# A change to a kernel

A Trainium2 kernel in raw Bass. Each change is traced through the code before it is run; then its result is given, and at the end why.

## The inputs

From the reference program:

~~~python
kernel_name = 'mk_gnn_preln_d2_gnn_r8_0da2e2'
~~~

The reference program's inputs, by name, type and shape:

~~~text
x: float32 [12500, 32]
src: int32 [200000]
dst: int32 [200000]
edge_attr_3: float32 [200000, 3]
L0_gnn_stn1_w: float32 [125, 1, 64]
L0_gnn_stn1_b: float32 [64]
L0_gnn_stn2_w: float32 [125, 64, 64]
L0_gnn_stn2_b: float32 [64]
L0_gnn_stn3_w: float32 [64, 64]
L0_gnn_stn3_b: float32 [64]
L0_gnn_stn4_w: float32 [64, 3]
L0_gnn_stn4_b: float32 [3]
L0_gnn_conv_w: float32 [125, 32, 32]
L0_gnn_conv_b: float32 [32]
L1_gnn_W_gat: float32 [32, 128]
L1_gnn_attn_l: float32 [4, 32]
L1_gnn_attn_r: float32 [4, 32]
L1_gnn_W_ih: float32 [96, 128]
L1_gnn_W_hh: float32 [96, 32]
L1_gnn_b_ih: float32 [96]
L1_gnn_b_hh: float32 [96]
~~~

## The kernel

This version passes the check below. Parts that the changes do not touch are left out, as marked.

~~~python
from contextlib import ExitStack
import concourse.bass as bass
from concourse import mybir
F32 = mybir.dt.float32
BF16 = mybir.dt.bfloat16
I32 = mybir.dt.int32
U32 = mybir.dt.uint32
ALU = mybir.AluOpType
ACT = mybir.ActivationFunctionType
X = mybir.AxisListType.X
P = 128
N = 12500
E = 200000
NB = -(-N // P)
NP = NB * P
NT = 1568
EP = P * NT
LAST = E - (P - 1) * NT
G = 8
# ... lines 20 to 26 left out
FEAT = 32
HID = 64
# ... lines 29 to 36 left out
TAIL = BROWS
# ... lines 38 to 48 left out
RING = 4
SET = 7
# ... lines 51 to 105 left out
def layer_norm_relu(dve, chain, act_turn, act_done, turn, out, x, tmp, stat):
# ... lines 107 to 115 left out
    dve.wait_ge(act_done, turn)
# ... lines 117 to 183 left out
def count_and_prefix(nc, c, d, sem):
# ... lines 185 to 189 left out
    with nc.Block() as block, ExitStack() as ctx:
# ... lines 191 to 197 left out
        follow, corner = sb("cnt_follow", [P, P]), sb("cnt_corner", [P, P])
# ... lines 199 to 215 left out
        def _(dve):
# ... lines 217 to 237 left out
            with dve.Fori(0, NG // 2) as i:
                for u in range(2):
                    dve.wait_ge(free, i * 2 + u + 1)
                    at = bass.ds((i * 2 + u) * G, G)
                    dve.tensor_tensor(lo_hot[:, u, :, :], bc(c.ramp_bf[:, :].unsqueeze(1), [P, G, P]),
                                      bc(c.src_lo[:, at].unsqueeze(2), [P, G, P]), ALU.is_equal).then_inc(made, 1)
                    dve.tensor_tensor(hi_hot[:, u, :, :], bc(c.ramp_bf[:, 0:NB].unsqueeze(1), [P, G, NB]),
                                      bc(c.src_hi[:, at].unsqueeze(2), [P, G, NB]), ALU.is_equal).then_inc(made, 1)
# ... lines 246 to 249 left out
            for k in range(0, NB, SET):
                at = slice(k, k + SET)
# ... lines 252 to 327 left out
        def _(pe):
# ... lines 329 to 335 left out
            def sums(k, cnt):
                pe.matmul(total[:, k * P:k * P + NB], c.ones[:, :], cnt, start=True, stop=True)
                pe.matmul(within[:, k * P:k * P + NB], c.after[:, :], cnt, start=True, stop=True).then_inc(counted, 1)
# ... lines 339 to 354 left out
            pe.transpose(turned[0:1, 2 * P:3 * P], most[:, :], c.ident[:, :]).then_inc(counted, 1)
# ... lines 356 to 363 left out
def sort_edges(nc, c, d, sem):
# ... lines 365 to 380 left out
    with nc.Block() as block, ExitStack() as ctx:
# ... lines 382 to 386 left out
        earlier = sb("rk_earlier", [P, 2, P])
        in_tile, before = sb("rk_in_tile", [P, 2, G]), sb("rk_before", [P, 2, G])
# ... lines 389 to 394 left out
        rows = ps("rk_rows_ps", [P, 2, G, P])
# ... lines 396 to 398 left out
        def _(dve):
            def hots(g, u):
                at = bass.ds(g * G, G)
                dve.tensor_tensor(lo_hot[:, u, :, :], bc(c.ramp_bf[:, :].unsqueeze(1), [P, G, P]),
                                  bc(c.src_lo[:, at].unsqueeze(2), [P, G, P]), ALU.is_equal).then_inc(hots_made, 1)
                dve.tensor_tensor(hi_hot[:, u, :, :], bc(c.ramp_bf[:, 0:NB].unsqueeze(1), [P, G, NB]),
                                  bc(c.src_hi[:, at].unsqueeze(2), [P, G, NB]), ALU.is_equal).then_inc(hots_made, 1)
            dve.memset(tail[:, :, :], -1.0).then_inc(tail_made, 1)
            dve.memset(blank[:, :, :], 0.0).then_inc(blank_made, 1)
            dve.memset(earlier[:, 0, :], 1.0).then_inc(earlier_made, 1)
            dve.tensor_copy(earlier[:, 1, :], c.before[:, :]).then_inc(earlier_made, 1)
# ... lines 410 to 413 left out
            with dve.Fori(0, NG // 2) as i:
                for u in range(2):
# ... lines 416 to 420 left out
                    for j in range(G):
# ... lines 422 to 427 left out
                        dve.tensor_tensor_reduce(junk_l[:, u, j, :], look[:, j % 2, 0:NB], hi_hot[:, u, j, :], 1.0, 0.0,
                                                 ALU.mult, ALU.add, before[:, u, j:j + 1]).then_inc(sums, 1)
# ... lines 430 to 445 left out
        def _(pe):
            def turn(g, u):
                pe.wait_ge(hots_made, g * 2 + 2)
                if not (isinstance(g, int) and g == 0):
                    pe.wait_ge(lo_ready, g * 4)
                for j in range(G):
                    last = pe.transpose(lo_ps[:, j, :], lo_hot[:, u, j, :], c.ident_bf[:, :])
                last.then_inc(turned, 1)
# ... lines 454 to 461 left out
            pe.matmul(run[:, 0:NB], c.ident[:, :], c.base[:, 0, :], start=True, stop=True).then_inc(updated, 1)
# ... lines 463 to 483 left out
        def _(act):
            def take_cols(g, u):
                act.activation(cols[:, u, :], c.src[:, bass.ds(g * G, G)], ACT.Copy).then_inc(cols_made, 1)
            def take_lo(u, q):
                act.activation(lo_t[:, u, 2 * q:2 * q + 2, :], lo_ps[:, 2 * q:2 * q + 2, :], ACT.Copy)\
# ... lines 489 to 491 left out
            act.activation(table[:, 0, :], run[:, 0:NB], ACT.Copy).then_inc(table_ready, 1)
# ... lines 493 to 495 left out
            with act.Fori(0, NG // 2) as i:
                for u in range(2):
# ... lines 498 to 501 left out
                    act.activation(rec[:, u, :, :], c.rec[:, bass.ds(g * G, G), :], ACT.Copy).then_inc(rec_ready, 1)
                    for k in range(G // 2):
                        act.wait_ge(updated, g * (G // 2) + k + 2)
                        act.activation(table[:, (k + 1) % 2, :], run[:, 0:NB], ACT.Copy).then_inc(table_ready, 1)
# ... lines 506 to 511 left out
        def _(pool):
            pool.wait_ge(tail_made, 1)
            for u in range(2):
                at = EP + u * (TAIL // 2)
                pool.dma_start(d.rec[at:at + TAIL // 2, :].rearrange("(p t) w -> p (t w)", p=P), tail[:, u, :])\
                    .then_inc(scattered[u], 16)
            with pool.Fori(0, NG // 2) as i:
# ... lines 519 to 529 left out
def block_loop(eng, passes, body, before=None, end=None):
    n = eng.value_load(passes, min_val=1, max_val=EP // BROWS + 1)
    with eng.Fori(0, n) as o:
        if before is not None:
            before(o)
        with eng.Fori(0, NB // 2) as h:
            for u in range(2):
                body(h * 2 + u, o * (NB // 2) + h, u)
        if end is not None:
            end(o)
class Offsets:
# ... lines 541 to 550 left out
    def step(self, dve, o):
# ... lines 552 to 556 left out
def hat_sides(act, c, pos, hat, sides, bend, bent, count, ready):
    for j, knot, scale in ((0, 0, -4.0), (4, 1, 4.0)):
        act.activation(hat[:, :, :, j], pos, ACT.Relu, bias=c.knots[:, knot:knot + 1], scale=scale)
    for k, knot, scale in ((0, 2, -4.0), (1, 3, 4.0)):
        act.activation(sides[:, :, :, k], pos, ACT.Relu, bias=c.knots[:, knot:knot + 1], scale=scale)
    act.activation(bend, pos, ACT.Abs, bias=c.knots[:, 3:4], scale=4.0).then_inc(bent, 1)
    act.wait_ge(bent, count)
    act.activation(hat[:, :, :, 2], bend, ACT.Relu, bias=c.knots[:, 0:1], scale=-1.0).then_inc(ready, 1)
def conv_of_ones(nc, c, d, sem, conv_out):
# ... lines 566 to 573 left out
    added = sem("c1_added")
# ... lines 575 to 582 left out
    with nc.Block() as block, ExitStack() as ctx:
# ... lines 584 to 593 left out
        wsb = sb("c1_w", [K, HID])
# ... lines 595 to 598 left out
        def _(sp):
# ... lines 600 to 603 left out
            def body(b, pair, u):
                sp.wait_ge(summed, pair * 2 + u + 1)
                sp.wait_ge(copied, (pair * 2 + u) * 2 + 2)
                off = sp.value_load(offsets.now[0:1, bass.ds(b, 1)], min_val=0, max_val=EP)
                sp.dma_start(rin[:, u, :, :], d.rec[bass.ds(off, BROWS), :].rearrange("(p t) w -> p t w", t=BT))\
                    .then_inc(loaded[u], 16)
            block_loop(sp, c.block_passes[:, 0:1], body, before=next_pass)
        @block.vector
        def _(dve):
            dve.memset(conv_out, 0.0).then_inc(cleared, 1)
# ... lines 614 to 616 left out
            dve.sem_inc(added, 2)
            def body(b, pair, u):
                item = pair * 2 + u
                def after_step(n):
                    dve.wait_ge(seq, item * steps + n)
                def make_mark(t):
                    w = slice(t, t + half)
                    dve.tensor_tensor(mark[:, u, w, :], bc(rel[:, w].unsqueeze(2), [P, half, P]),
                                      bc(c.ramp[:, :].unsqueeze(1), [P, half, P]), ALU.is_equal).then_inc(mark_made, 1)
                def make_basis(t):
                    w = slice(t, t + half)
                    dve.tensor_tensor(basis[:, u, w, :, :],
                                      bc(plane[:, u, w, :, :].rearrange("p t a b -> p t (a b)").unsqueeze(3),
                                         [P, half, 25, 5]),
                                      bc(hat[:, u, w, 2, :].unsqueeze(2), [P, half, 25, 5]), ALU.mult)\
                        .then_inc(basis_made, 1)
                dve.wait_ge(summed, item + 1)
                dve.wait_ge(loaded[u], pair * 16 + 16)
                dve.tensor_scalar(rel[:, :], rin[:, u, :, 0], c.first[:, bass.ds(b, 1)], None, ALU.subtract)\
                    .then_inc(seq, 1)
                after_step(1)
                make_mark(0)
                dve.wait_ge(sides_made, item + 1)
                for k in range(2):
                    dve.scalar_tensor_tensor(hat[:, u, :, :, 1 + 2 * k], hat[:, u, :, :, 4 * k], -2.0, sides[:, u, :, :, k],
                                             ALU.mult, ALU.add).then_inc(hats_made, 1)
                dve.wait_ge(hats_made, item * 2 + 2)
                dve.tensor_tensor(plane[:, u, :, :, :], bc(hat[:, u, :, 0, :].unsqueeze(3), [P, BT, 5, 5]),
                                  bc(hat[:, u, :, 1, :].unsqueeze(2), [P, BT, 5, 5]), ALU.mult).then_inc(seq, 1)
                make_mark(half)
                after_step(2)
                make_basis(0)
                make_basis(half)
                dve.wait_ge(mark_made, item * 2 + 2)
                dve.sem_inc(seq, 1)
            def next_pass(o):
                dve.wait_ge(kept, o * (NB * 16) + (NB * 16 + 32))
                offsets.step(dve, o)
            block_loop(dve, c.block_passes[:, 0:1], body, end=next_pass)
        @block.tensor
        def _(pe):
            pe.wait_ge(weight_loaded, 16)
            pe.matmul(back[0][0:1, 0:1], c.zeros[:, 0:1], c.zeros[:, 0:1], start=True, stop=True).then_inc(summed, 2)
            def mix(b, item, u):
                pe.wait_ge(added, item + 1)
                pe.matmul(back[u][:, 0:HID], c.ident[:, :],
                          conv_out[:, bass.ds(b, 1), :].rearrange("p b o -> p (b o)"), start=True, stop=False)
                pe.wait_ge(sums_taken, item + 3)
                pe.matmul(back[u][:, 0:HID], sums[:, u, :], wsb[:, :], start=False, stop=True).then_inc(mixed, 1)
            def body(b, pair, u):
                item = pair * 2 + u
                pe.wait_ge(sums_taken, item + 1)
                for t in range(BT):
                    if t % half == 0:
                        pe.wait_ge(mark_made, item * 2 + t // half + 1)
                        pe.wait_ge(basis_made, item * 2 + t // half + 1)
                    last = pe.matmul(acc[u][:, 0:P], basis[:, u, t, :, :].rearrange("p a b -> p (a b)"), mark[:, u, t, :],
                                     start=(t == 0), stop=(t == BT - 1))
                last.then_inc(summed, 1)
                if u == 1:
                    mix(b - 1, item - 1, 0)
                    mix(b, item, 1)
            block_loop(pe, c.block_passes[:, 0:1], body)
        @block.scalar
        def _(act):
# ... lines 682 to 687 left out
            def take(b, item, u):
                act.wait_ge(mixed, item + 1)
                act.activation(conv_out[:, bass.ds(b, 1), :].rearrange("p b o -> p (b o)"), back[u][:, 0:HID], ACT.Copy)\
                    .then_inc(added, 1)
            def prepare(b, pair, u):
# ... lines 693 to 695 left out
                act.activation(keep[:, u, :, 0:1], rin[:, u, :, 0:1], ACT.Copy).then_inc(copied, 1)
                act.activation(keep[:, u, :, 1:4], rin[:, u, :, 2:5], ACT.Copy).then_inc(copied, 1)
                hat_sides(act, c, rin[:, u, :, 2:5], hat[:, u, :, :, :], sides[:, u, :, :, :], bend[:, u, :, :], bent,
                          item + 1, sides_made)
            def store(b, pair, u):
# ... lines 701 to 705 left out
                off = act.value_load(offsets.now[0:1, bass.ds(b, 1)], min_val=0, max_val=EP)
                act.dma_start(d.rows[bass.ds(off, BROWS), HID:HID + KEEP].rearrange("(p t) w -> p t w", t=BT),
                              keep[:, u, :, :]).then_inc(kept, 16)
            def take_sums(item, u):
                act.wait_ge(summed, item + 3)
                act.activation(sums[:, u, :], acc[u][:, 0:P], ACT.Copy).then_inc(sums_taken, 1)
            n = act.value_load(c.block_passes[:, 0:1], min_val=1, max_val=EP // BROWS + 1)
            with act.Fori(0, n) as o:
# ... lines 714 to 716 left out
                with act.Fori(0, NB // 2 - 1) as h:
# ... lines 718 to 731 left out
def flow_conv(nc, c, d, sem, name, turn, table, width, feats, outs, weight, conv_out, moved):
    first_word = HID - width
    words = width + (KEEP if moved is None else 4)
    src_word = width
    gathered = c.gathered[turn]
    stored = c.stored[turn]
# ... lines 738 to 750 left out
    added = sem(f"{name}_added")
    weight_loaded = sem(f"{name}_weight")
    need_ready = sem(f"{name}_need_ready")
    cleared = sem(f"{name}_cleared")
    pieces = GW2 // 2
    slot = SLOT_OF[turn]
    tiles = RING * slot
    turns, slots = NT // tiles, NT // slot
    loads = 16 * (GW2 if moved is None else GW2 + 1)
# ... lines 760 to 765 stand in the diff
        b_pe_turn, b_act_turn = sem("mt_pe_turn"), sem("mt_act_turn")
        b_mixed, b_low, b_opened, b_deep, b_moved, b_rowed, b_stored, b_clear = (
            sem(f"mt_{x}") for x in ("mixed", "low", "opened", "deep", "moved", "rowed", "stored", "clear"))
    with nc.Block() as block, ExitStack() as ctx:
        sb, ps, _ = allocators(nc, ctx)
        ring = sb(f"{name}_ring", [P, RING, slot, width])
        at = sb(f"{name}_at", [P, 2, RING, slot], U32)
# ... lines 773 to 788 left out
        if moved is None:
            bias2 = sb("mt_bias2", [P, HID])
            w3, b3, b3_neg = sb("mt_w3", [HID, HID]), sb("mt_b3", [HID, 1]), sb("mt_b3_neg", [HID, 1])
            w4, b4 = sb("mt_w4", [HID, 3]), sb("mt_b4", [1, 3])
            v1, under1, over1, fall1, hid2 = (sb(f"mt_{n}", [P, HID]) for n in ("v1", "under1", "over1", "fall1", "hid2"))
            hid2_t, under2, over2, fall2, hid3 = (sb(f"mt_{n}", [HID, P]) for n in ("hid2_t", "under2", "over2", "fall2",
                                                                                 "hid3"))
            row, step = sb("mt_row", [P, 36]), sb("mt_step", [P, 4])
            turn_ps, deep_ps = ps("mt_turn_ps", [P, 512]), ps("mt_deep_ps", [P, 512])
        if moved is not None:
# ... lines 799 to 804 left out
        def _(pool):
            rows_v = d.rows[0:EP, first_word:HID].rearrange("(t p) w -> p t w", p=P)
            def take_places(t, h):
                pool.tensor_copy(at[:, h, :, :].rearrange("p u g -> p (u g)"), c.dst_at[:, bass.ds(t * tiles, tiles)])\
                    .then_inc(at_made, 1)
            def gather_slot(h, u):
                for j in range(slot):
                    pool.indirect_dma_start(
                        out=ring[:, u, j, :], out_offset=None, in_=table,
                        in_offset=bass.IndirectOffsetOnAxis(ap=at[:, h, u, j:j + 1], axis=0)).then_inc(gathered[u], 16)
            def store_slot(t, u):
                pool.wait_ge(gathered[u], t * (16 * slot) + 16 * slot)
                pool.sem_inc(pool_turn, 1)
                pool.dma_start(rows_v[:, bass.ds(t * tiles + u * slot, slot), :], ring[:, u, :, :]).then_inc(stored[u], 16)
# ... lines 819 to 834 left out
            with pool.Fori(0, (turns - 1) // 2 - (1 if turns % 2 else 0)) as i:
# ... lines 836 to 844 left out
        def _(sp):
            offsets.load(sp)
            if moved is None:
                sp.dma_start(bias2[:, :], broadcast_row(d.stn2_b, HID)).then_inc(b_loaded, 16)
                sp.dma_start(w3[:, :], d.stn3_w).then_inc(b_loaded, 16)
                sp.dma_start(b3[:, :], d.stn3_b.rearrange("(o a) -> o a", a=1)).then_inc(b_loaded, 16)
                sp.dma_start(w4[:, :], d.stn4_w).then_inc(b_loaded, 16)
                sp.dma_start(b4[:, :], d.stn4_b.rearrange("(a o) -> a o", a=1)).then_inc(b_loaded, 16)
            sp.dma_start(wsb[:, :, :], weight).then_inc(weight_loaded, 16)
            def load_windows(o, b):
                landed = sp.value_load(need[0:1, bass.ds(b, 1)], min_val=1, max_val=slots)
                sp.wait_ge(done, landed)
                sp.sem_inc(sp_turn, 1)
                for q in range(2):
                    sp.wait_ge(spread_made, (o * NB + b) * (2 * pieces) + (q + 1) * pieces)
                    for half in range(2):
                        _, offs = nc.values_load_multi_w_load_instructions(
                            offsets.now[0:1, bass.ds(b * NW + (q * 2 + half) * G, G)], engines=(sp.engine,),
                            min_val=0, max_val=EP,
                            skip_runtime_bounds_check_because="prefix sums of EP counts, kept under EP by a pass's step")
                        for w in range(G):
                            sp.dma_start(rin[:, q, half * G + w, :],
                                         d.rows[bass.ds(offs[w], P), first_word:first_word + words])\
                                .then_inc(loaded[q], 16)
                    if moved is not None:
                        sp.dma_start(trow[:, q, :, :].rearrange("p n k -> p (n k)"),
                                     bc(moved[bass.ds(b * P + q * GW2 * WN, GW2 * WN), :]
# ... lines 872 to 874 left out
            with sp.Fori(0, n) as o:
# ... lines 876 to 878 left out
                sp.wait_ge(spread_made, o * (NB * 2 * pieces) + 2 * pieces)
                sp.sem_inc(sp_turn, 1)
                with sp.Fori(0, NB) as b:
                    load_windows(o, b)
        @block.vector
        def _(dve):
            dve.memset(conv_out, 0.0).then_inc(cleared, 1)
            dve.tensor_copy(need[:, :], c.need[:, turn, :]).then_inc(need_ready, 1)
            dve.wait_ge(cleared, 1)
            dve.sem_inc(added, 1)
            dve.sem_inc(spread_made, 2 * pieces)
            if moved is None:
                dve.memset(row[:, :], 0.0).then_inc(b_clear, 1)
# ... lines 892 to 914 stand in the diff
                    dve.wait_ge(seq, m * steps + n)
                def make_spread(*ks):
                    for k in ks:
                        w = slice(k * 2, k * 2 + 2)
                        dve.tensor_tensor(spread[:, q, w, :, :], bc(mark[:, q, w, :].unsqueeze(2), [P, 2, feats, WN]),
# ... lines 920 to 927 stand in the diff
                                      ALU.is_equal).then_inc(seq, 1)
                def make_plane(h):
                    dve.tensor_tensor(plane[:, q, :, :, :], bc(h[:, :, 0, :].unsqueeze(3), [P, GW2, 5, 5]),
                                      bc(h[:, :, 1, :].unsqueeze(2), [P, GW2, 5, 5]), ALU.mult).then_inc(seq, 1)
                def make_basis(h):
                    for w in (slice(0, G), slice(G, GW2)):
                        dve.tensor_tensor(basis[:, q, w, :, :],
                                          bc(plane[:, q, w, :, :].rearrange("p g a b -> p g (a b)").unsqueeze(3),
                                             [P, G, 25, 5]),
                                          bc(h[:, w, 2, :].unsqueeze(2), [P, G, 25, 5]), ALU.mult)\
                            .then_inc(basis_made, 1)
                        if w.start == 0:
# ... lines 940 to 945 stand in the diff
                    h = rin[:, q, :, src_word + 4:src_word + 19].rearrange("p w (k j) -> p w k j", j=5)
                    make_plane(h)
                    after_step(1)
                    make_mark()
                    after_step(2)
                    make_basis(h)
                    after_step(3)
                    make_spread(*range(pieces))
# ... lines 954 to 960 left out
                dve.tensor_tensor(tsel[:, :, :, :].rearrange("p g r k -> p (g r) k"),
                                  bc(mark[:, q, :, :].rearrange("p g r -> p (g r)").unsqueeze(2), [P, GW2 * WN, 3]),
                                  trow[:, q, :, 0:3], ALU.mult).then_inc(seq, 1)
# ... lines 964 to 976 left out
                dve.scalar_tensor_tensor(hat[:, q, :, :, 1::2].rearrange("p g k j -> p (g k) j"),
                                         hat[:, q, :, :, 0::4].rearrange("p g k j -> p (g k) j"), -2.0,
                                         sides[:, q, :, :, :].rearrange("p g k j -> p (g k) j"),
                                         ALU.mult, ALU.add).then_inc(seq, 1)
                make_spread(6)
                after_step(8)
                make_plane(hat[:, q, :, :, :])
                make_spread(7)
                after_step(9)
# ... lines 986 to 998 stand in the diff
        @block.tensor
# ... lines 1000 to 1024 stand in the diff
                pe.sem_inc(b_moved, 1)
            def body(b, item, q):
                m = item * 2 + q
                for w in range(GW2):
                    pp = q * pieces + w // 2
                    if w % G == 0:
                        pe.wait_ge(basis_made, m * 2 + w // G + 1)
                    if w % 2 == 0:
                        pe.wait_ge(spread_made, (m + 2) * pieces + w // 2 + 1)
                        pe.wait_ge(taken, item * (2 * pieces) + pp + 1)
                    last = pe.matmul(acc[pp % BANKS][:, (w % 2) * WN * feats:(w % 2 + 1) * WN * feats],
                                     basis[:, q, w, :, :].rearrange("p a b -> p (a b)"),
# ... lines 1037 to 1044 stand in the diff
                for i in range(each):
                    for k in range(strips):
                        f = k * each + i
                        last = pe.matmul(mix[k * outs:(k + 1) * outs, 0:P], wsb[:, f, :], sums[:, f, :],
                                         start=(i == 0), stop=(i == each - 1))
                last.then_inc(mixed, 1)
                pe.wait_ge(added, item + 1)
                pe.matmul(back[:, 0:outs], c.ident[:, :],
                          conv_out[:, bass.ds(b, 1), :].rearrange("p b o -> p (b o)"), start=True, stop=False)
                pe.wait_ge(mixed_taken, item + 1)
                pe.matmul(back[:, 0:outs], mix_sb[0:strips * outs, :], stack, start=False, stop=True)\
# ... lines 1056 to 1104 stand in the diff
                act.sem_inc(b_copied, 1)
                act.sem_inc(b_opened, 1)
                act.sem_inc(b_rowed, 1)
                act.sem_inc(b_stored, 32)
            n = act.value_load(c.passes[0], min_val=1, max_val=EP // P)
            with act.Fori(0, n) as o:
                def take_sums(b, q):
                    item = o * NB + b
                    for pp in range(q * pieces, (q + 1) * pieces):
                        act.wait_ge(summed, item * (2 * pieces) + 2 * pieces + pp + 1)
                        act.activation(
# ... lines 1116 to 1123 stand in the diff
                    act.activation(mix_sb[0:strips * outs, :], mix[0:strips * outs, 0:P], ACT.Copy)\
                        .then_inc(mixed_taken, 1)
                    act.wait_ge(turned, item + 1)
                    act.activation(conv_out[:, bass.ds(b, 1), :].rearrange("p b o -> p (b o)"), back[:, 0:outs],
                                   ACT.Copy).then_inc(added, 1)
                def make_sides(b, q):
                    if moved is not None:
                        m = (o * NB + b) * 2 + q
                        act.wait_ge(placed, m + 1)
                        hat_sides(act, c, pos[:, q, :, :], hat[:, q, :, :, :], sides[:, q, :, :, :], bend[:, :, :], bent,
                                  m + 1, sides_made)
                def block_of(b):
                    make_sides(b, 1)
                    take_sums(b, 0)
                    if not (isinstance(b, int) and b == NB - 1):
# ... lines 1139 to 1153 stand in the diff
def broadcast_row(row, n):
    return bc(row.rearrange("(a n) -> a n", a=1), [P, n])
def elu(dve, chain, act_turn, act_done, turn, v, low):
    chain(dve.tensor_scalar(low, v, 0.0, None, ALU.min))
    dve.sem_inc(act_turn, 1)
    dve.wait_ge(act_done, turn)
    chain(dve.scalar_tensor_tensor(v, v, 0.0, low, ALU.max, ALU.add))
    chain(dve.tensor_scalar(v, v, -1.0, None, ALU.add))
def conv_to_hidden(nc, c, d, sem, name, hid, bias_dram, table):
    loaded, chain_sem = sem(f"{name}_loaded"), sem(f"{name}_chain")
    low_ready, exp_ready, stored, made = (sem(f"{name}_{x}") for x in ("low", "exp", "stored", "made"))
    with nc.Block() as block, ExitStack() as ctx:
        sb, _, _ = allocators(nc, ctx)
        low = sb(f"{name}_low_sb", [P, NB, HID])
        bias = sb(f"{name}_bias", [P, HID])
        @block.sync
        def _(sp):
            sp.dma_start(bias[:, :], broadcast_row(bias_dram, HID)).then_inc(loaded, 16)
            if table is not None:
                sp.wait_ge(made, 1)
                sp.dma_start(node_view(table, HID), hid).then_inc(stored, 16)
                sp.wait_ge(stored, 16)
        @block.scalar
        def _(act):
            act.wait_ge(low_ready, 1)
            act.activation(low[:, :, :], low[:, :, :], ACT.Exp).then_inc(exp_ready, 1)
        @block.vector
        def _(dve):
            chain = Chain(dve, chain_sem)
            chain(dve.tensor_scalar(c.rdeg[:, :], c.deg[:, :], 1.0, None, ALU.max))
            chain(dve.reciprocal(c.rdeg[:, :], c.rdeg[:, :]))
            chain(dve.tensor_tensor(hid, hid, bc(c.rdeg[:, :].unsqueeze(2), [P, NB, HID]), ALU.mult))
            dve.wait_ge(loaded, 16)
            chain(dve.tensor_tensor(hid, hid, bc(bias[:, :].unsqueeze(1), [P, NB, HID]), ALU.add))
            elu(dve, chain, low_ready, exp_ready, 1, hid, low[:, :, :])
            dve.sem_inc(made, 1)
def second_norm(nc, c, d, sem):
# ... lines 1191 to 1195 left out
    with nc.Block() as block, ExitStack() as ctx:
        sb, ps, _ = allocators(nc, ctx)
        bias = sb("n2_bias", [P, FEAT])
# ... lines 1199 to 1207 left out
        def _(sp):
            sp.dma_start(bias[:, :], broadcast_row(d.conv_b, FEAT)).then_inc(loaded, 16)
# ... lines 1210 to 1217 left out
        def _(act):
            act.wait_ge(var_ready, 1)
            act.activation(stat[:, 2, :], stat[:, 1, :], ACT.Sqrt).then_inc(std_ready, 1)
            for s in range(NB // SET):
# ... lines 1222 to 1224 left out
                act.activation(h_t[:, :], turned_ps[:, 0:cols], ACT.Copy).then_inc(copied, 1)
        @block.tensor
        def _(pe):
            pe.wait_ge(normed, 1)
            for s in range(NB // SET):
                if s:
                    pe.wait_ge(copied, s)
                for j in range(SET):
                    last = pe.transpose(turned_ps[:, j * P:(j + 1) * P], c.h[:, s * SET + j, :], c.ident[:, :])
# ... lines 1234 to 1242 left out
        def _(dve):
            chain = Chain(dve, chain_sem)
            dve.wait_ge(loaded, 64)
            chain(dve.tensor_tensor(c.sum3[:, :, :], c.sum3[:, :, :], bc(c.rdeg[:, :].unsqueeze(2), [P, NB, FEAT]),
                                    ALU.mult))
            chain(dve.tensor_tensor(c.sum3[:, :, :], c.sum3[:, :, :], bc(bias[:, :].unsqueeze(1), [P, NB, FEAT]),
# ... lines 1249 to 1251 left out
            for k in range(2):
                chain(dve.tensor_tensor(prod[:, k, :], wg[:, :], attn[:, k, :], ALU.mult))
# ... lines 1254 to 1264 left out
def attention_flow(nc, c, d, sem, out):
# ... lines 1266 to 1270 left out
    prod_made, summed, added = (sem(f"at_{x}") for x in ("prod_made", "summed", "added"))
# ... lines 1272 to 1282 left out
    with nc.Block() as block, ExitStack() as ctx:
# ... lines 1284 to 1300 left out
        bias = sb("gr_bias", [FEAT + 1, 2, H3])
        wg, wg_t, both = sb("gr_wg", [P, P]), sb("gr_wg_t", [P, P]), sb("gr_both", [P, P])
# ... lines 1303 to 1311 left out
        def _(sp):
            key_v = d.src_key[0:EP, :].rearrange("(s p j) w -> s p (j w)", p=P, j=AT_SLOT)
            rows_v = d.rows4[0:EP, :].rearrange("(s p j) w -> s p (j w)", p=P, j=AT_SLOT)
            def load_places(s, u):
                sp.dma_start(place[:, u, :].bitcast(F32), key_v[bass.ds(s, 1), :, :].rearrange("s p j -> (s p) j"))\
# ... lines 1317 to 1322 left out
            sp.dma_start(bias[FEAT:FEAT + 1, 0, :], d.b_ih.rearrange("(a f) -> a f", a=1)).then_inc(loaded, 16)
            sp.dma_start(bias[FEAT:FEAT + 1, 1, :], d.b_hh.rearrange("(a f) -> a f", a=1)).then_inc(loaded, 16)
            sp.wait_ge(wg_cleared, 1)
            for h in range(HEADS):
                at = slice(h * FEAT, (h + 1) * FEAT)
                sp.dma_start(wg[at, at], d.W_gat[:, at]).then_inc(wg_loaded, 16)
            n = sp.value_load(c.run_passes[0:1, 0:1], min_val=1, max_val=EP // RUN + 1)
            with sp.Fori(0, n) as o:
                sp.wait_ge(pass_begun, o + 1)
                sp.sem_inc(sp_turn, 1)
                with sp.Fori(0, AT_TURNS - 1) as t:
                    for u in range(AT_RING):
                        sp.wait_ge(gathered[u], t * (16 * AT_SLOT) + 16 * AT_SLOT)
                        sp.sem_inc(sp_turn, 1)
                        sp.dma_start(rows_v[bass.ds(t * AT_RING + u, 1), :, :].rearrange("s p w -> (s p) w"),
# ... lines 1338 to 1355 left out
        def _(pool):
# ... lines 1357 to 1380 left out
            with pool.Fori(0, n) as o:
# ... lines 1382 to 1385 left out
                with pool.Fori(0, lead) as t:
                    gather_turn(o, t)
                with pool.Fori(0, rest) as i:
                    gather_turn(o, i + lead)
                    load_runs(o, i, i + cover)
                with pool.Fori(rest, NB // 2) as i:
# ... lines 1392 to 1406 left out
        def _(dve):
# ... lines 1408 to 1428 left out
            chain(dve.tensor_tensor(whh_t[FEAT:FEAT + 1, 0:2 * FEAT], bias[FEAT:FEAT + 1, 0, 0:2 * FEAT],
                                    bias[FEAT:FEAT + 1, 1, 0:2 * FEAT], ALU.add))
            chain(dve.tensor_copy(whh_t[FEAT:FEAT + 1, 2 * FEAT:H3], bias[FEAT:FEAT + 1, 0, 2 * FEAT:H3]))
# ... lines 1432 to 1437 left out
            def scale(i, item):
                pair = bass.ds(i * 2, 2)
                dve.wait_ge(added, item * 2 + (NB + 2))
                dve.wait_ge(turned, item + 1)
                dve.tensor_copy(hs[:, :, :], c.h[:, pair, :]).then_inc(gate_seq, 1)
                dve.tensor_scalar(rden[:, :, :], c.acc[:, pair, P:P + HEADS], 1e-30, None, ALU.max).then_inc(gate_seq, 1)
                dve.wait_ge(gate_seq, item * gate_steps + 2)
                dve.reciprocal(rden[:, :, :], rden[:, :, :]).then_inc(gate_seq, 1)
                dve.wait_ge(gate_seq, item * gate_steps + 3)
                for v in range(2):
                    last = dve.tensor_tensor(xs[:, v, :, :],
                                             c.acc[:, bass.ds(i * 2 + v, 1), 0:P].rearrange("p b (h f) -> p (b h) f", h=HEADS),
                                             bc(rden[:, v, :].unsqueeze(2), [P, HEADS, FEAT]), ALU.mult)
                    if v == 0:
                        last.then_inc(gate_seq, 1)
                last.then_inc(scaled, 1)
            def gate(i, item):
# ... lines 1455 to 1457 left out
                dve.tensor_tensor(gap[:, :, :], g_ps[:, :, H3:P], rz[:, :, 0:FEAT], ALU.mult).then_inc(gate_seq, 1)
# ... lines 1459 to 1463 left out
                dve.tensor_tensor(gap[:, :, :], gap[:, :, :], rz[:, :, FEAT:2 * FEAT], ALU.mult).then_inc(gate_seq, 1)
# ... lines 1465 to 1474 left out
            def body(b, item, v):
# ... lines 1476 to 1487 left out
                dve.scalar_tensor_tensor(s, s, SLOPE, s, ALU.mult, ALU.max).then_inc(seq, 1)
# ... lines 1489 to 1502 left out
                dve.wait_ge(added, item + 1)
                den = c.acc[:, bass.ds(b, 1), P:P + HEADS].rearrange("p b h -> p (b h)")
                dve.tensor_tensor(den, den, weight[:, v, RUN, :], ALU.mult).then_inc(seq, 1)
# ... lines 1506 to 1520 left out
                dve.wait_ge(added, item + (NB - 1))
# ... lines 1522 to 1524 left out
            with dve.Fori(0, n) as o:
                dve.wait_ge(pass_begun, o + 1)
                dve.sem_inc(dve_turn, 1)
                def attend(i):
                    for v in range(2):
                        dve.wait_ge(run_loaded[v], i * 16 + 16)
                    dve.tensor_copy(run_at[:, :], runs[:, bass.ds(i * 2 + 2, 2)]).then_inc(run_at_made, 1)
# ... lines 1532 to 1549 left out
        def _(act):
            act.sem_inc(added, NB)
            def weigh(item, v):
                act.wait_ge(exp_ready, item * 2 + 2)
                act.activation(weight[:, v, :, :], weight[:, v, :, :], ACT.Exp).then_inc(exp_done, 1)
            def take(b, item, v):
                act.wait_ge(summed, item + 3)
                act.activation(c.acc[:, bass.ds(b, 1), 0:P].rearrange("p b f -> p (b f)"), sums[:, v, :], ACT.Copy)\
                    .then_inc(added, 1)
            def lift(item):
                act.wait_ge(turned, item + 2)
                act.activation(x_t[:, :, :].rearrange("p v n -> p (v n)"), x_ps[:, 0:2 * P], ACT.Copy)
                act.activation(h_t[0:FEAT, :, :].rearrange("p v n -> p (v n)"), h_ps[:, 0:2 * P], ACT.Copy).then_inc(copied, 1)
            def open_gates(item):
# ... lines 1564 to 1568 left out
                act.activation(decay[:, :, :], low[:, :, :], ACT.Exp).then_inc(decayed, 1)
# ... lines 1570 to 1585 left out
        def _(pe):
# ... lines 1587 to 1591 left out
            pe.transpose(w_ps[0:FEAT, P:P + H3], whh[:, :], c.ident[0:H3, 0:H3]).then_inc(w_turned, 1)
# ... lines 1593 to 1629 left out
    d.hid_table, d.feat_table, d.move = dram("hid_table", [NP, HID]), dram("feat_table", [NP, 36]), dram("move", [NP, 4])
    d.rows = dram("rows", [EP + TAIL, RWORDS])
# ... lines 1632 to 1650 left out
        c.ident, c.before, c.after = sb("ident", [P, P]), sb("before", [P, P]), sb("after", [P, P])
        c.stack2, c.stack4 = sb("stack2", [P, P // 2]), sb("stack4", [P, P // 4])
        c.ones, c.zeros = sb("ones", [P, P]), sb("zeros", [P, P], BF16)
        c.x, c.h = sb("x_sb", [P, NB, FEAT]), sb("h", [P, NB, FEAT])
        c.deg, c.rdeg = sb("deg", [P, NB]), sb("rdeg", [P, NB])
# ... lines 1656 to 1702 left out
~~~

## The check

Each version is built for the chip and then run in the instruction-level simulator with its race detector on. The run must end, and the outputs must be finite and agree with the reference within bounds. A version can fail by a data race, a semaphore race, a deadlock, NaN or inf, wrong values, a read of memory that it has not written, or a refusal by the build. The simulator fills memory that was never written with NaN and refuses most reads of bytes that still belong to an earlier tile.

## Change 1, to the kernel above

~~~diff
--- before.py
+++ after.py
@@ -760,6 +760,10 @@
     steps = 4 if moved is None else 9
     placed, bent, sides_made = sem(f"{name}_placed"), sem(f"{name}_bent"), sem(f"{name}_sides_made")
     pair = 2 * WN * feats
+    head = 3 if moved is None else 1
+    def earlier(f, b, item, n):
+        if moved is None and not (isinstance(b, int) and b < n):
+            f(b - n, item - n)
     if moved is None:
         b_loaded, b_neg, b_scaled, b_bent, b_lifted, b_hidden, b_turned, b_copied = (
             sem(f"mt_{x}") for x in ("loaded", "neg", "scaled", "bent", "lifted", "hidden", "turned", "copied"))
@@ -892,23 +896,20 @@
                 dve.memset(step[:, :], 0.0).then_inc(b_clear, 1)
                 dve.wait_ge(b_loaded, 16 * 5)
                 dve.tensor_scalar(b3_neg[:, :], b3[:, :], -1.0, None, ALU.mult).then_inc(b_neg, 1)
-            def follow(k, item, at):
-                if moved is not None:
-                    return
-                if at == (0, 3):
-                    dve.wait_ge(added, item + 2)
-                    dve.scalar_tensor_tensor(v1[:, :], conv_out[:, bass.ds(k, 1), :].rearrange("p b o -> p (b o)"),
-                                             c.rdeg[:, bass.ds(k, 1)], bias2[:, :], ALU.mult, ALU.add).then_inc(b_scaled, 1)
-                elif at == (1, 1):
-                    dve.wait_ge(b_lifted, item * 2 + 2)
-                    dve.wait_ge(b_turned, item + 1)
-                    dve.scalar_tensor_tensor(hid2[:, :], over1[:, :], -1.0, fall1[:, :], ALU.add, ALU.add)\
-                        .then_inc(b_hidden, 1)
-                elif at == (1, 7):
-                    dve.wait_ge(b_opened, item * 2 + 3)
-                    dve.wait_ge(b_moved, item + 1)
-                    dve.scalar_tensor_tensor(hid3[:, :], over2[:, :], -1.0, fall2[:, :], ALU.add, ALU.add)\
-                        .then_inc(b_deep, 1)
+            def scale(k, item):
+                dve.wait_ge(added, item + 2)
+                dve.scalar_tensor_tensor(v1[:, :], conv_out[:, bass.ds(k, 1), :].rearrange("p b o -> p (b o)"),
+                                         c.rdeg[:, bass.ds(k, 1)], bias2[:, :], ALU.mult, ALU.add).then_inc(b_scaled, 1)
+            def hide(k, item):
+                dve.wait_ge(b_lifted, item * 2 + 2)
+                dve.wait_ge(b_turned, item + 1)
+                dve.scalar_tensor_tensor(hid2[:, :], over1[:, :], -1.0, fall1[:, :], ALU.add, ALU.add)\
+                    .then_inc(b_hidden, 1)
+            def deepen(k, item):
+                dve.wait_ge(b_opened, item * 2 + 3)
+                dve.wait_ge(b_moved, item + 1)
+                dve.scalar_tensor_tensor(hid3[:, :], over2[:, :], -1.0, fall2[:, :], ALU.add, ALU.add)\
+                    .then_inc(b_deep, 1)
             def body(b, item, q):
                 m = item * 2 + q
                 def after_step(n):
@@ -920,8 +921,8 @@
                                           bc(rin[:, q, w, 0:feats].unsqueeze(3), [P, 2, feats, WN]), ALU.mult)\
                             .then_inc(spread_made, 1)
                         dve.wait_ge(spread_made, (m + 2) * pieces + k + 1)
-                        if not (isinstance(b, int) and b == 0):
-                            follow(b - 1, item - 1, (q, k))
+                        if (q, k) == (0, 1):
+                            earlier(deepen, b, item, 3)
                 def make_mark():
                     dve.tensor_tensor(mark[:, q, :, :], bc(rel[:, :].unsqueeze(2), [P, GW2, WN]),
                                       c.window_ramp[:, 2 * q:2 * q + 2, :, :].rearrange("p a g r -> p (a g) r"),
@@ -940,6 +941,7 @@
                             dve.wait_ge(basis_made, m * 2 + 1)
                 dve.wait_ge(loaded[q], (item + 1) * loads)
                 dve.wait_ge(summed, m * pieces + pieces)
+                earlier(hide if q else scale, b, item, 2)
                 dve.tensor_scalar(rel[:, :], rin[:, q, :, src_word], c.first[:, bass.ds(b, 1)], None, ALU.subtract)\
                     .then_inc(seq, 1)
                 if moved is None:
@@ -986,13 +988,14 @@
                 make_basis(hat[:, q, :, :, :])
             n = dve.value_load(c.passes[0], min_val=1, max_val=EP // P)
             with dve.Fori(0, n) as o:
-                for q in range(2):
-                    body(0, o * NB, q)
-                with dve.Fori(1, NB) as b:
+                for b in range(head):
                     for q in range(2):
                         body(b, o * NB + b, q)
-                for k in range(2 * pieces):
-                    follow(NB - 1, o * NB + NB - 1, divmod(k, pieces))
+                with dve.Fori(head, NB) as b:
+                    for q in range(2):
+                        body(b, o * NB + b, q)
+                for f, back_by in ((deepen, 3), (scale, 2), (hide, 2), (deepen, 2), (scale, 1), (hide, 1), (deepen, 1)):
+                    earlier(f, NB, o * NB + NB, back_by)
                 offsets.step(dve, o)
                 dve.tensor_scalar(need[:, :], need[:, :], float(slots), float(slots), ALU.add, ALU.min)\
                     .then_inc(need_ready, 1)
@@ -1000,25 +1003,22 @@
         def _(pe):
             pe.sem_inc(summed, 2 * pieces)
             pe.wait_ge(weight_loaded, 16)
-            def follow(item, k, at):
-                if moved is not None:
-                    return
-                if at == (1, 2):
-                    pe.wait_ge(b_hidden, item + 1)
-                    pe.wait_ge(b_copied, item + 1)
-                    pe.sem_inc(b_pe_turn, 1)
-                    pe.transpose(turn_ps[0:HID, 0:P], hid2[:, :], c.ident[:, :]).then_inc(b_turned, 1)
-                elif at == (1, 4):
-                    pe.wait_ge(b_copied, item + 2)
-                    pe.wait_ge(b_opened, item * 2 + 1)
-                    pe.sem_inc(b_pe_turn, 1)
-                    pe.matmul(deep_ps[0:HID, 0:P], w3[:, :], hid2_t[:, :], start=True, stop=True).then_inc(b_mixed, 1)
-                elif at == (2, 0):
-                    pe.wait_ge(b_deep, item + 1)
-                    pe.wait_ge(b_rowed, item * 3 + 1)
-                    pe.matmul(turn_ps[:, 2 * P:2 * P + 3], hid3[:, :], w4[:, :], start=True, stop=False)
-                    pe.matmul(turn_ps[:, 2 * P:2 * P + 3], c.ones[0:1, :], b4[:, :], start=False, stop=True)\
-                        .then_inc(b_moved, 1)
+            def turn(k, item):
+                pe.wait_ge(b_hidden, item + 1)
+                pe.wait_ge(b_copied, item + 1)
+                pe.sem_inc(b_pe_turn, 1)
+                pe.transpose(turn_ps[0:HID, 0:P], hid2[:, :], c.ident[:, :]).then_inc(b_turned, 1)
+            def third(k, item):
+                pe.wait_ge(b_copied, item + 2)
+                pe.wait_ge(b_opened, item * 2 + 1)
+                pe.sem_inc(b_pe_turn, 1)
+                pe.matmul(deep_ps[0:HID, 0:P], w3[:, :], hid2_t[:, :], start=True, stop=True).then_inc(b_mixed, 1)
+            def shift(k, item):
+                pe.wait_ge(b_deep, item + 1)
+                pe.wait_ge(b_rowed, item * 3 + 1)
+                pe.matmul(turn_ps[:, 2 * P:2 * P + 3], hid3[:, :], w4[:, :], start=True, stop=False)
+                pe.matmul(turn_ps[:, 2 * P:2 * P + 3], c.ones[0:1, :], b4[:, :], start=False, stop=True)\
+                    .then_inc(b_moved, 1)
             if moved is None:
                 pe.wait_ge(b_loaded, 16 * 5)
                 pe.sem_inc(b_turned, 1)
@@ -1037,8 +1037,10 @@
                                      spread[:, q, w, :, :].rearrange("p f n -> p (f n)"), start=True, stop=True)
                     if w % 2:
                         last.then_inc(summed, 1)
-                        if not (isinstance(b, int) and b == 0):
-                            follow(item - 1, b - 1, (q, w // 2))
+                        if (q, w // 2) == (0, 2):
+                            earlier(turn, b, item, 2)
+                        elif (q, w // 2) == (0, 5):
+                            earlier(third, b, item, 2)
             def after(b, item):
                 pe.wait_ge(taken, (item + 1) * (2 * pieces) + BANKS)
                 each = feats // strips
@@ -1056,49 +1058,48 @@
                     .then_inc(turned, 1)
             n = pe.value_load(c.passes[0], min_val=1, max_val=EP // P)
             with pe.Fori(0, n) as o:
-                for q in range(2):
-                    body(0, o * NB, q)
-                after(0, o * NB)
-                with pe.Fori(1, NB) as b:
+                def block_of(b):
                     for q in range(2):
                         body(b, o * NB + b, q)
                     after(b, o * NB + b)
-                    follow(o * NB + b - 1, b - 1, (2, 0))
-                for k in range(2 * pieces + 1):
-                    follow(o * NB + NB - 1, NB - 1, divmod(k, pieces))
+                    earlier(shift, b, o * NB + b, 2)
+                for b in range(head):
+                    block_of(b)
+                with pe.Fori(head, NB) as b:
+                    block_of(b)
+                for back_by in (2, 1):
+                    for f in (turn, third, shift):
+                        earlier(f, NB, o * NB + NB, back_by)
         @block.scalar
         def _(act):
             act.sem_inc(taken, BANKS)
-            def follow(k, item, at):
-                if moved is not None:
-                    return
-                if at == (0, 5):
-                    act.wait_ge(b_scaled, item + 1)
-                    act.activation(under1[:, :], v1[:, :], ACT.Relu, scale=-1.0).then_inc(b_bent, 1)
-                    act.activation(over1[:, :], v1[:, :], ACT.Relu).then_inc(b_lifted, 1)
-                    act.wait_ge(b_bent, item + 1)
-                    act.activation(fall1[:, :], under1[:, :], ACT.Exp, scale=-1.0).then_inc(b_lifted, 1)
-                elif at == (1, 2):
-                    act.wait_ge(b_turned, item + 2)
-                    act.activation(hid2_t[:, :], turn_ps[0:HID, 0:P], ACT.Copy).then_inc(b_copied, 1)
-                elif at == (1, 4):
-                    act.wait_ge(b_mixed, item + 1)
-                    act.activation(under2[:, :], deep_ps[0:HID, 0:P], ACT.Relu, bias=b3_neg[:, 0:1], scale=-1.0)\
-                        .then_inc(b_low, 1)
-                    act.activation(over2[:, :], deep_ps[0:HID, 0:P], ACT.Relu, bias=b3[:, 0:1]).then_inc(b_opened, 1)
-                    act.wait_ge(b_low, item + 1)
-                    act.activation(fall2[:, :], under2[:, :], ACT.Exp, scale=-1.0).then_inc(b_opened, 1)
-                elif at == (2, 0):
-                    act.wait_ge(b_stored, item * 32 + 32)
-                    act.activation(row[:, 0:FEAT], c.h[:, bass.ds(k, 1), :].rearrange("p b f -> p (b f)"), ACT.Copy)\
-                        .then_inc(b_rowed, 1)
-                    act.wait_ge(b_moved, item + 2)
-                    act.activation(row[:, FEAT:FEAT + 3], turn_ps[:, 2 * P:2 * P + 3], ACT.Copy).then_inc(b_rowed, 1)
-                    act.activation(step[:, 0:3], turn_ps[:, 2 * P:2 * P + 3], ACT.Copy).then_inc(b_rowed, 1)
-                    act.wait_ge(b_rowed, item * 3 + 4)
-                    rows = bass.ds(k * P, P)
-                    act.dma_start(d.feat_table[rows, :], row[:, :]).then_inc(b_stored, 16)
-                    act.dma_start(d.move[rows, :], step[:, :]).then_inc(b_stored, 16)
+            def lift(k, item):
+                act.wait_ge(b_scaled, item + 1)
+                act.activation(under1[:, :], v1[:, :], ACT.Relu, scale=-1.0).then_inc(b_bent, 1)
+                act.activation(over1[:, :], v1[:, :], ACT.Relu).then_inc(b_lifted, 1)
+                act.wait_ge(b_bent, item + 1)
+                act.activation(fall1[:, :], under1[:, :], ACT.Exp, scale=-1.0).then_inc(b_lifted, 1)
+            def copy_turned(k, item):
+                act.wait_ge(b_turned, item + 2)
+                act.activation(hid2_t[:, :], turn_ps[0:HID, 0:P], ACT.Copy).then_inc(b_copied, 1)
+            def lift_deep(k, item):
+                act.wait_ge(b_mixed, item + 1)
+                act.activation(under2[:, :], deep_ps[0:HID, 0:P], ACT.Relu, bias=b3_neg[:, 0:1], scale=-1.0)\
+                    .then_inc(b_low, 1)
+                act.activation(over2[:, :], deep_ps[0:HID, 0:P], ACT.Relu, bias=b3[:, 0:1]).then_inc(b_opened, 1)
+                act.wait_ge(b_low, item + 1)
+                act.activation(fall2[:, :], under2[:, :], ACT.Exp, scale=-1.0).then_inc(b_opened, 1)
+            def store_rows(k, item):
+                act.wait_ge(b_stored, item * 32 + 32)
+                act.activation(row[:, 0:FEAT], c.h[:, bass.ds(k, 1), :].rearrange("p b f -> p (b f)"), ACT.Copy)\
+                    .then_inc(b_rowed, 1)
+                act.wait_ge(b_moved, item + 2)
+                act.activation(row[:, FEAT:FEAT + 3], turn_ps[:, 2 * P:2 * P + 3], ACT.Copy).then_inc(b_rowed, 1)
+                act.activation(step[:, 0:3], turn_ps[:, 2 * P:2 * P + 3], ACT.Copy).then_inc(b_rowed, 1)
+                act.wait_ge(b_rowed, item * 3 + 4)
+                rows = bass.ds(k * P, P)
+                act.dma_start(d.feat_table[rows, :], row[:, :]).then_inc(b_stored, 16)
+                act.dma_start(d.move[rows, :], step[:, :]).then_inc(b_stored, 16)
             if moved is None:
                 act.wait_ge(b_neg, 1)
                 act.wait_ge(b_clear, 2)
@@ -1116,8 +1117,12 @@
                             sums[:, :, pp * 2 * WN:(pp + 1) * 2 * WN].rearrange("p f (k n) -> p k f n", n=WN),
                             acc[pp % BANKS][:, 0:pair].rearrange("p (k f n) -> p k f n", k=2, n=WN), ACT.Copy)\
                             .then_inc(taken, 1)
-                        if not (isinstance(b, int) and b == 0):
-                            follow(b - 1, item - 1, (q, pp - q * pieces))
+                        if pp == 3:
+                            earlier(copy_turned, b, item, 2)
+                        elif pp == 7:
+                            earlier(lift_deep, b, item, 2)
+                        elif pp == 12:
+                            earlier(lift, b, item, 1)
                 def take_block(b):
                     item = o * NB + b
                     act.wait_ge(mixed, item + 1)
@@ -1139,15 +1144,16 @@
                         make_sides(b + 1, 0)
                     take_sums(b, 1)
                     take_block(b)
-                    if not (isinstance(b, int) and b == 0):
-                        follow(b - 1, o * NB + b - 1, (2, 0))
+                    earlier(store_rows, b, o * NB + b, 2)
                 make_sides(0, 0)
-                block_of(0)
-                with act.Fori(1, NB - 1) as b:
+                for b in range(head):
+                    block_of(b)
+                with act.Fori(head, NB - 1) as b:
                     block_of(b)
                 block_of(NB - 1)
-                for k in range(2 * pieces + 1):
-                    follow(NB - 1, o * NB + NB - 1, divmod(k, pieces))
+                for f, back_by in ((copy_turned, 2), (lift_deep, 2), (lift, 1), (store_rows, 2),
+                                   (copy_turned, 1), (lift_deep, 1), (store_rows, 1)):
+                    earlier(f, NB, o * NB + NB, back_by)
             if moved is None:
                 act.wait_ge(b_stored, n * (NB * 32) + 32)
                 act.sem_inc(b_act_turn, 1)
~~~

### Trace

1. Hunks in order.
 - New `head` (3 when `moved is None`, else 1) and `earlier(f, b, item, n)`, which calls `f(b - n, item - n)`.
 - DVE: `follow` splits into `scale` (writes v1), `hide` (hid2), `deepen` (hid3).
 - DVE body: `deepen` of b-3 goes after spread (0,1). `scale` of b-2 goes at the start of q=0, and `hide` of b-2 at the start of q=1.
 - DVE loop: `head` unrolled blocks, a Fori from `head`, and a seven-call tail.
 - PE: `turn` (turn_ps cols 0:P), `third` (deep_ps), `shift` (turn_ps cols 2P:2P+3). All run for b-2: after piece 2, after piece 5, and after `after`.
 - ACT: `copy_turned` of b-2 at pp 3, `lift_deep` of b-2 at pp 7, `lift` of b-1 at pp 12, `store_rows` of b-2 after `take_block`. Tail rewritten.

2. Names and indices. PE's inner `turn` hides the parameter `turn` only inside that function; the printed uses of the parameter are in the outer function and in DVE. For `moved` not None, `earlier` does nothing and `head` = 1 restores the old loops. NB = 98. At b=2, `scale` gets k=0; at b=3, `deepen` gets k=0. In the tail, `earlier(f, 98, o*98+98, n)` gives k = 98-n. DVE scales, hides and deepens each of 0..97 exactly once: in-loop k reaches 95 for scale and hide, and 94 for deepen, with the tail doing the rest. PE tail does 96 and 97. ACT in-loop `lift` reaches 96 and the tail does 97. Counts match.

3. Does ACT at pp 12 of block b deadlock? `lift(b-1)` waits `b_scaled` for `scale(b-1)`, which DVE issues at the start of block b+1. That start needs summed >= 16(b+1)+8. With the initial 16, this means q=0 of block b is summed. Its eight pieces need at most 8 takes of block b, and ACT has done 13. It also needs added >= b+1, so take_block(b-1), which is done. The wait can be met.

4. Can PE's wait inside block b be met? `turn(b-2)` at (0,2) needs `hide(b-2)`, at the start of DVE q=1 in block b. That start needs summed >= 16b+16, so only earlier blocks. `hide` itself needs `lift(b-2)` (ACT block b-1) and turn(b-3). `third` after piece 5 needs `copy_turned` after ACT's pp 3, which needs pieces 0 to 3 and the turn. `shift(b-2)` after block b needs `deepen(b-2)` in DVE block b+1, whose start needs only q=0 of block b summed. No cycle.

5. Last trip. `shift(95)` in PE block 97 is fed by the DVE tail's first call, `(deepen, 3)`. `lift(96)` at ACT block 97 pp 12 is fed by `(scale, 2)`. `hide(96)` needs turn(95), already in PE block 97. `deepen(96)` needs `lift_deep(96)` in the ACT tail, fed by PE tail `third(96)`. `scale(97)` then frees `lift(97)`. The tail drains.

6. SBUF reuse.
 - v1: `scale(k)` follows `hide(k-1)`, which waited b_lifted >= 2(k-1)+2, so both readers of v1 are done.
 - over1/fall1: `lift(k)` waits on `scale(k)`, after `hide(k-1)` on DVE, a strict FIFO queue in the Trainium skill's PSUM page.
 - over2/fall2: `lift_deep(k)` needs third(k), turn(k), hide(k). `deepen(k-1)` is in the same DVE block's q=0, before that hide.
 - hid2 is held by `b_turned >= k+1`, hid3 by `b_moved >= k+1`, and row and step by `b_stored`.

 These close.

7. deep_ps: `third(k)` waits `b_opened >= 2k+1`. Initial 1 plus two per block makes that both outputs of `lift_deep(k-1)`, whose second follows both deep_ps reads. Closed by that wait.

8. turn_ps is [P, 512] fp32, 2048 bytes per partition, one bank. PE writes it in `turn` (partitions 0:64, cols 0:128) and `shift` (cols 256:259). ACT reads it in `copy_turned` and twice in `store_rows`. Question: what holds `turn(k)` until `store_rows(k-1)` has read the bank? `turn` waits `b_hidden >= k+1` and `b_copied >= k+1`. The second covers only `copy_turned(k-1)`, ACT block k+1 pp 3.

9. The old chain through `b_hidden`: hide(k) needed lift(k), and ACT ran lift(k) at (0,5) of block k+1, after store_rows(k-1) at the end of block k. The bank reads were thus done before hid2 appeared.

10. The new chain, with k=10: ACT block 11 runs copy_turned(9), lift_deep(9), lift(10) at pp 12, take_block(11), then store_rows(9). So lift(10) now precedes store_rows(9). DVE hide(10) in block 12 needs lift(10) and turn(9), neither of which implies store_rows(9). DVE's earlier deepen(9) needs lift_deep(9) and shift(8), also no cover.

11. Other possible orders on PE. After block 11, `shift(9)` raises b_moved, which frees ACT's two reads of cols 256:259. PE goes on to block 12 pieces 0 to 2 and then turn(10). Piece 2 needs taken >= 12*16+3. `after(11)` already waited for 12*16+BANKS, so with BANKS at least 3 nothing new from ACT is needed. BANKS is not printed; four single banks (mix, back, turn_ps, deep_ps) would leave up to four. Even a smaller BANKS is only a timing detail if ACT's block 12 takes were awaited, and three or more is the natural fit for the eight banks. `b_rowed`, the semaphore that the row reads increment, is awaited on PE only by `shift(10)`, after turn(10).

12. Consequence: a PE write into partitions 0:64 of the bank and an ACT read of the same bank over 128 partitions have no order. The columns differ, but the Trainium skill's PSUM page says two engines on one bank and quadrant collide even at disjoint columns. The tail repeats it less tightly: turn(97) needs lift(97), which precedes store_rows(96).

13. Weighing. Deadlock, counts and SBUF reuse close. What stays open is turn_ps: `lift` moved ahead of the previous block's `store_rows`, so `b_hidden` no longer carries the read's completion to PE. Values would probably agree because the columns are disjoint, so the expected failure is a report of an unordered bank conflict. The remaining doubts are the unseen BANKS and whether the overlap is reported at bank granularity.

Verdict before the run: it fails with a data race (chance of passing: 27 in 100).

### Result

The version failed with a data race.

~~~text
PsumBankConflict: PSUM bank conflict (core 0): PE WRITE(mt_turn_ps) and the earlier Activation READ(mt_turn_ps) both use PSUM bank 6, partitions 0-31, and nothing orders them: the earlier instruction is Activation instruction #3114 and engine PE is only synchronized with Activation instructions through #3110.
Prior Instruction I-5052 : ACT Activation out=[dt.float32@mt_step_set:[[4, 128], [1, 3]]] in=[dt.float32@mt_turn_ps_set+256:[[512, 128], [1, 3]], 0, 1, 0] func=ActivationFunctionType.Copy  update:S[mt_rowed]++1
Current Instruction I-4513 :  PE Matmult out=[dt.float32@mt_turn_ps_set:[[512, 64], [1, 128]]] in=[dt.float32@ident_set:[[128, 128], [1, 128]], dt.float32@mt_hid2_set:[[64, 128], [1, 64]]] start_tensor_calc=True stop_tensor_calc=True is_transpose=True tile_size=(128, 64) tile_position=(0, 0)  update:S[mt_turned]++1
~~~

## Trying a fix

Steps 10 to 12 found it: Activation #3114 is `store_rows`' last `turn_ps` read, into `step`; the PE Matmult into bank 6 is `turn`, covered only through #3110. `turn(k)` needs `b_rowed >= 3k+1`, before its `sem_inc`; waiting keeps the new schedule. No other printed PE write lacks this cover.

~~~diff
--- before.py
+++ after.py
@@ -1007,4 +1007,5 @@
                 pe.wait_ge(b_hidden, item + 1)
                 pe.wait_ge(b_copied, item + 1)
+                pe.wait_ge(b_rowed, item * 3 + 1)
                 pe.sem_inc(b_pe_turn, 1)
                 pe.transpose(turn_ps[0:HID, 0:P], hid2[:, :], c.ident[:, :]).then_inc(b_turned, 1)
~~~

Initial 1 plus three per block makes 3k+1 cover both reads of `store_rows(k-1)`. No cycle: that call needs `shift(k-1)`, which PE issues before `turn(k)`. In the tail, `store_rows(96)` waits on `shift(96)`, ahead of `turn(97)`, and `lift(97)` needs only `scale(97)` after `deepen(96)`. Later `b_rowed` increments follow the counted ones through ACT's own wait. The remaining risk is a second fault, hidden so far, that rests on left-out lines. Chance of passing: 88 in 100.

The patched version passed the check.

The run confirms that the wait in `turn` closes the reported conflict and that the loops drain; the patched version was not run on a chip. It is a cure: it orders the two bank accesses and keeps the new schedule. It gives up the overlap of `turn(k)` with `store_rows(k-1)`, and makes the wait in `shift` redundant. A separate bank for `shift` would likely serve if one is spare, which rests on left-out lines.

## Why change 1 failed

The deciding rule is the one on the Trainium skill's PSUM page: two engines on one bank and quadrant collide even at disjoint columns. Before the change, `store_rows(k-1)` stood at the end of the ACT block before the one that ran `lift(k)`, so `b_hidden` carried its completion to PE. On a chip an overlap raises `PSUM_COLLISION` and can corrupt the read (not run).

The trace in hindsight. Steps 8 to 10 decided it, and they hold: `b_copied` covers only `copy_turned(k-1)`, and `store_rows(9)` now stands behind `lift(10)` in one ACT block.

Step 11 is false in "Even a smaller BANKS is only a timing detail". Piece 2 needs `taken` at 195 against 192 + BANKS, so at BANKS 2 it would await a block-12 take queued behind `store_rows(9)`, which would order the pair.

Step 13's "Values would probably agree because the columns are disjoint" can be meant only for the simulator and does not carry over to a chip: the PSUM page has colliding reads mostly returning wrong data, at disjoint columns too.

The result settles the doubt about bank granularity. Step 12's tail case is closed in the patched version: on the first pass `turn(97)` waits for 292, which is 1 + 3 * 97.

To carry over. When a pipelining change puts a producer ahead of other work on one engine, list the accesses now behind it whose completion its semaphore used to carry. For PSUM, check that each access by another engine to the same bank and quadrant is still ordered against them, reads and writes alike and even at disjoint columns.
